# A change to a kernel

A Trainium2 kernel in raw Bass. Each change is traced through the code before it is run; then its result is given, and at the end why.

## The reference

~~~python
import numpy as np
import jax
import jax.numpy as jnp
def _softmax(x, axis=-1):
    return jax.nn.softmax(x, axis=axis)
def _gelu(x):
    return jax.nn.gelu(x, approximate=True)
def _silu(x):
    return jax.nn.silu(x)
def _sigmoid(x):
    return jax.nn.sigmoid(x)
def _layernorm(x, axis=-1, eps=1e-05):
    m = jnp.mean(x, axis=axis, keepdims=True)
    v = jnp.var(x, axis=axis, keepdims=True)
    return (x - m) / jnp.sqrt(v + eps)
def _scatter_add(tgt, idx, src, axis=0):
    return tgt.at[idx].add(src)
def _segment_sum(src, seg, n):
    return jax.ops.segment_sum(src, seg, n)
kernel_name = 'mk_sandwich_d1_jaxref_r4_96e569'
def setup_inputs(seed: int=0):
    np.random.seed(seed)
    _w = jnp.asarray
    def _L0_attn_setup():
        import jax, jax.numpy as jnp
        import numpy as np
        import math
        FRAME_SIZE = 144
        GAMMA = 0.5
        NUM_HEADS = 32
        def rotate_half(x):
            x1, x2 = jnp.split(x, 2, axis=-1)
            return jnp.concatenate([-x2, x1], axis=-1)
        def apply_rope(x, freqs):
            return x * jnp.cos(freqs) + rotate_half(x) * jnp.sin(freqs)
        def rope_freqs(length, dim):
            theta = 10000.0 ** (-jnp.arange(0, dim, 2, dtype=jnp.float32) / dim)
            f = jnp.arange(length, dtype=jnp.float32)[:, None] * theta[None, :]
            return jnp.concatenate([f, f], axis=-1)
        key = jax.random.key(seed)
        ks = jax.random.split(key, 9)
        B, T, C = (2, 512, 512)
        s = 0.02
        return {'hidden_states': jax.random.normal(ks[0], (B, T, C), jnp.float32), 'Wq': jax.random.normal(ks[1], (C, C), jnp.float32) * s, 'bq': jnp.zeros((C,), jnp.float32), 'Wk': jax.random.normal(ks[2], (C, C), jnp.float32) * s, 'bk': jnp.zeros((C,), jnp.float32), 'Wv': jax.random.normal(ks[3], (C, C), jnp.float32) * s, 'bv': jnp.zeros((C,), jnp.float32), 'Wo': jax.random.normal(ks[4], (C, C), jnp.float32) * s, 'bo': jnp.zeros((C,), jnp.float32)}
    _L0_attn_in = _L0_attn_setup()
    def _L0_ffn_setup():
        import jax, jax.numpy as jnp
        import numpy as np
        HIDDEN = 512
        INTER = 1408
        B, S = (2, 512)
        def _ternary(key, shape):
            return jax.random.randint(key, shape, -1, 2).astype(jnp.float32)
        key = jax.random.key(seed)
        ks = jax.random.split(key, 7)
        x = jax.random.normal(ks[0], (B, S, HIDDEN), dtype=jnp.float32)
        gate_w = _ternary(ks[1], (INTER, HIDDEN))
        up_w = _ternary(ks[2], (INTER, HIDDEN))
        down_w = _ternary(ks[3], (HIDDEN, INTER))
        gate_s = jax.random.uniform(ks[4], (INTER,), minval=0.01, maxval=0.1, dtype=jnp.float32)
        up_s = jax.random.uniform(ks[5], (INTER,), minval=0.01, maxval=0.1, dtype=jnp.float32)
        down_s = jax.random.uniform(ks[6], (HIDDEN,), minval=0.01, maxval=0.1, dtype=jnp.float32)
        return {'x': x, 'gate_w': gate_w, 'up_w': up_w, 'down_w': down_w, 'gate_s': gate_s, 'up_s': up_s, 'down_s': down_s}
    _L0_ffn_in = _L0_ffn_setup()
    _d = {'L0_attn_hidden_states': _L0_attn_in['hidden_states'], 'L0_attn_Wq': _L0_attn_in['Wq'], 'L0_attn_bq': _L0_attn_in['bq'], 'L0_attn_Wk': _L0_attn_in['Wk'], 'L0_attn_bk': _L0_attn_in['bk'], 'L0_attn_Wv': _L0_attn_in['Wv'], 'L0_attn_bv': _L0_attn_in['bv'], 'L0_attn_Wo': _L0_attn_in['Wo'], 'L0_attn_bo': _L0_attn_in['bo'], 'L0_ffn_gate_w': _L0_ffn_in['gate_w'], 'L0_ffn_up_w': _L0_ffn_in['up_w'], 'L0_ffn_down_w': _L0_ffn_in['down_w'], 'L0_ffn_gate_s': _L0_ffn_in['gate_s'], 'L0_ffn_up_s': _L0_ffn_in['up_s'], 'L0_ffn_down_s': _L0_ffn_in['down_s']}
    _x0 = _d['L0_attn_hidden_states']
    _d['L0_attn_hidden_states'] = jax.random.normal(jax.random.fold_in(jax.random.key(seed), 1), (16, 512, 512), dtype=_x0.dtype)
    del _x0
    return _d
def reference(L0_attn_hidden_states, L0_attn_Wq, L0_attn_bq, L0_attn_Wk, L0_attn_bk, L0_attn_Wv, L0_attn_bv, L0_attn_Wo, L0_attn_bo, L0_ffn_gate_w, L0_ffn_up_w, L0_ffn_down_w, L0_ffn_gate_s, L0_ffn_up_s, L0_ffn_down_s):
    def _L0_attn_ref(hidden_states, Wq, bq, Wk, bk, Wv, bv, Wo, bo):
        import jax, jax.numpy as jnp
        import numpy as np
        import math
        FRAME_SIZE = 144
        GAMMA = 0.5
        NUM_HEADS = 32
        def rotate_half(x):
            x1, x2 = jnp.split(x, 2, axis=-1)
            return jnp.concatenate([-x2, x1], axis=-1)
        def apply_rope(x, freqs):
            return x * jnp.cos(freqs) + rotate_half(x) * jnp.sin(freqs)
        def rope_freqs(length, dim):
            theta = 10000.0 ** (-jnp.arange(0, dim, 2, dtype=jnp.float32) / dim)
            f = jnp.arange(length, dtype=jnp.float32)[:, None] * theta[None, :]
            return jnp.concatenate([f, f], axis=-1)
        B, T, C = hidden_states.shape
        H = NUM_HEADS
        dh = C // H
        def split_heads(x):
            return x.reshape(B, T, H, dh).transpose(0, 2, 1, 3)
        q = split_heads(hidden_states @ Wq.T + bq)
        k = split_heads(hidden_states @ Wk.T + bk)
        v = split_heads(hidden_states @ Wv.T + bv)
        freqs_abs = rope_freqs(T, dh)[None, None]
        q = apply_rope(q, freqs_abs)
        k = apply_rope(k, freqs_abs)
        temporal_ids = jnp.floor((jnp.arange(T) // FRAME_SIZE).astype(jnp.float32) * GAMMA).astype(jnp.int32)
        n_temp = int(math.floor((T - 1) // FRAME_SIZE * GAMMA)) + 1
        freqs_temp = rope_freqs(n_temp, dh)[temporal_ids][None, None]
        q = apply_rope(q, freqs_temp)
        k = apply_rope(k, freqs_temp)
        scores = jnp.einsum('bhqd,bhkd->bhqk', q, k) / math.sqrt(dh)
        causal = jnp.tril(jnp.ones((T, T), dtype=bool))
        scores = jnp.where(causal[None, None], scores, -jnp.inf)
        weights = jax.nn.softmax(scores, axis=-1)
        out = jnp.einsum('bhqk,bhkd->bhqd', weights, v)
        out = out.transpose(0, 2, 1, 3).reshape(B, T, H * dh)
        return out @ Wo.T + bo
    def _L0_ffn_ref(x, gate_w, up_w, down_w, gate_s, up_s, down_s):
        import jax, jax.numpy as jnp
        import numpy as np
        HIDDEN = 512
        INTER = 1408
        B, S = (2, 512)
        def _ternary(key, shape):
            return jax.random.randint(key, shape, -1, 2).astype(jnp.float32)
        b, s, h = x.shape
        xf = x.reshape(b * s, h)
        g = jnp.einsum('th,ih->ti', xf, gate_w) * gate_s
        u = jnp.einsum('th,ih->ti', xf, up_w) * up_s
        hdn = jax.nn.silu(g) * u
        out = jnp.einsum('ti,hi->th', hdn, down_w) * down_s
        return out.reshape(b, s, -1)
    x = L0_attn_hidden_states
    x = x + _layernorm(_L0_attn_ref(_layernorm(x, axis=-1), L0_attn_Wq, L0_attn_bq, L0_attn_Wk, L0_attn_bk, L0_attn_Wv, L0_attn_bv, L0_attn_Wo, L0_attn_bo), axis=-1)
    x = x + _layernorm(_L0_ffn_ref(_layernorm(x, axis=-1), L0_ffn_gate_w, L0_ffn_up_w, L0_ffn_down_w, L0_ffn_gate_s, L0_ffn_up_s, L0_ffn_down_s), axis=-1)
    return x
_drawn_inputs = setup_inputs
def setup_inputs(seed=0):
    import zlib
    import numpy as np
    out = dict(_drawn_inputs(seed))
    spreads = {'L0_attn_bq': (0.0, 0.8),
     'L0_attn_bk': (0.0, 0.8),
     'L0_attn_bv': (0.0, 0.1),
     'L0_attn_bo': (0.0, 0.1)}
    factors = {}
    for name, (base, spread) in spreads.items():
        noise = np.random.default_rng([zlib.crc32(name.encode()), seed]).standard_normal(out[name].shape)
        drawn = base * np.exp(spread * noise) if base else spread * noise
        out[name] = jnp.asarray(drawn.astype(out[name].dtype))
    for name, factor in factors.items():
        out[name] = (out[name] * factor).astype(out[name].dtype)
    return out
~~~

## The kernel

This version passes the check below. Parts that the changes do not touch are left out, as marked.

~~~python
from contextlib import ExitStack
import numpy as np
import concourse.bass as bass
from concourse import mybir
F32 = mybir.dt.float32
F16 = mybir.dt.float16
I32 = mybir.dt.int32
ALU = mybir.AluOpType
ACT = mybir.ActivationFunctionType
AX = mybir.AxisListType
RMAX = bass.bass_isa.ReduceOp.max
P = 128
NB, T, C = 16, 512, 512
H, DH = 32, 16
NT = T // P
NC = C // P
INTER = 1408
# ... lines 18 to 21 left out
NG = H // HG
SLOT = 64
SHIFT_UNIT = 32768.0
NU = 5
def held(engine, value):
    return value if isinstance(value, int) else engine.to_reg(value)
def wait_if_any(engine, semaphore, value):
    if not isinstance(value, int) or value > 0:
        engine.wait_ge(semaphore, value)
SCALE_STEPS = 4
def power_of_two_scales(dve, nc, link, largest_all, power, scale, unscale, reduced):
    dve.wait_ge(reduced, 1)
    link(nc.vector.tensor_scalar(power, largest_all, 2.0 ** -60, 2.0 ** 60, ALU.max, ALU.min))
    link(nc.vector.tensor_scalar(power.bitcast(I32), power.bitcast(I32), EXPONENT_BITS, None, ALU.bitwise_and))
    link(nc.vector.reciprocal(scale, power))
# ... lines 37 to 43 stand in the diff
            return ctx.enter_context(nc.sbuf_tensor(name, shape, dt))
        def pb(name, shape, dt=F32):
            return ctx.enter_context(nc.psum_tensor(name, shape, dt))
        def sem(name):
            return ctx.enter_context(nc.semaphore(name))
        W = NC * C // 2
        shared = sb("shared", [P, 3 * NC * INTER])
        def part(first, words):
            return shared[:, first:first + words]
        out_hi = sb("out_hi", [P, NC, C], F16)
        out_lo = sb("out_lo", [P, NC, C], F16)
        w_hi = [part(n * W, W).bitcast(F16).rearrange("p (c o) -> p c o", c=NC) for n in range(3)] + [out_hi]
        w_lo = [part((3 + n) * W, W).bitcast(F16).rearrange("p (c o) -> p c o", c=NC) for n in range(3)] + [out_lo]
        xn = part(6 * W, NT * C).rearrange("p (t c) -> p t c", t=NT)
        xT_hi = part(8 * W, NC * T).bitcast(F16).rearrange("p (i c t) -> p i c t", i=2, c=NC)
        xT_lo = part(10 * W, NC * T).bitcast(F16).rearrange("p (i c t) -> p i c t", i=2, c=NC)
        biased = part(12 * W, 2 * T).rearrange("p (b t) -> p b t", b=2)
        turned = part(12 * W + 2 * T, T)
        roped = part(12 * W + 3 * T, 2 * T).rearrange("p (b t) -> p b t", b=2)
        half = part(12 * W + 5 * T, 2 * T).bitcast(F16).rearrange("p (b h t) -> p b h t", b=2, h=2)
        cos_sb = part(12 * W + 7 * T, T)
        sin_sb = part(12 * W + 8 * T, T)
# ... lines 66 to 70 left out
        ident16 = sb("ident16", [P, P], F16)
        causal = sb("causal", [P, T])
        neg_half = sb("neg_half", [P, NT])
        largest = sb("largest", [P, 8])
        largest_all = sb("largest_all", [P, 4])
# ... lines 76 to 80 left out
        xr = sb("xr", [P, NT, C])
        aT_hi = sb("aT_hi", [P, NC + 2, T], F16)
        aT_lo = sb("aT_lo", [P, NC + 2, T], F16)
        qT = sb("qT", [P, NC, 4, T], F16)
        kT = sb("kT", [P, NC, 4, T], F16)
# ... lines 86 to 91 left out
        shift = sb("shift", [P, NT, 2, 2, 2], F16)
        shift_rows = sb("shift_rows", [P, 2, T], F16)
        oT = sb("oT", [P, T])
        averaged = sb("averaged", [P, T])
        spread = sb("spread", [P, T])
# ... lines 97 to 114 left out
        xb16 = xb[:, :, :].bitcast(F16)
        NP = 24
        PIECE = 3 * NC * INTER // NP
        FIRST_PASS = 1
        SCALES_IN = FIRST_PASS + NP // 4
        SECOND_PASS = SCALES_IN + 1
        REST_IN = SECOND_PASS + NP // 4
        raw_piece = sb("raw_piece", [P, PIECE])
        split_piece = sb("split_piece", [P, 2, PIECE], F16)
        scales = sb("scales", [P, 2, NI])
        down_row = sb("down_row", [P, C])
        f_largest_pieces = sb("f_largest_pieces", [P, 3, NP // 3])
        f_largest = sb("f_largest", [P, 5])
        f_largest_all = sb("f_largest_all", [P, 5])
        f_power = sb("f_power", [P, 4])
        f_scale = sb("f_scale", [P, 4])
        f_unscale = sb("f_unscale", [P, 4])
        gate_scale = sb("gate_scale", [P, NI])
# ... lines 133 to 139 stand in the diff
        down_hi, down_lo = [part(k * G, G).bitcast(F16).rearrange("p (b c) -> p b c", b=NI) for k in (4, 5)]
        early, late = [probs[:, b, :, :, :].rearrange("p u j t -> p (u j t)") for b in range(2)]
        f_xn = early[:, 0:NT * C].rearrange("p (t c) -> p t c", t=NT)
        f_xT = early[:, NT * C:2 * NT * C].bitcast(F16).rearrange("p (h c t) -> p h c t", h=2, c=NC)
# ... lines 144 to 162 left out
        piece_in = sem("piece_in")
        piece_max = sem("piece_max")
        piece_hi = sem("piece_hi")
        piece_lo = sem("piece_lo")
        piece_rest = sem("piece_rest")
        piece_out = sem("piece_out")
        f_weights_in = sem("f_weights_in")
        f_tables_in = sem("f_tables_in")
# ... lines 171 to 177 stand in the diff
        f_xr_in = sem("f_xr_in")
        out_done = sem("out_done")
# ... lines 180 to 200 left out
        pads_out = sem("pads_out")
        weights_hi = sem("weights_hi")
# ... lines 203 to 208 stand in the diff
        x_in = sem("x_in")
        xr_in = sem("xr_in")
        x1_out = sem("x1_out")
# ... lines 212 to 214 left out
        offset_ready = sem("offset_ready")
        xn_ready = sem("xn_ready")
        xT_full = sem("xT_full")
# ... lines 218 to 226 left out
        qk_lo = sem("qk_lo")
        slots_out = sem("slots_out")
        q_in = sem("q_in")
        k_in = sem("k_in")
        v_full = sem("v_full")
# ... lines 232 to 259 left out
        x1_ready = sem("x1_ready")
# ... lines 261 to 271 left out
        V_OR_OUT = (("v", 1, 0), ("v", 2, 0), ("v", 3, 0), ("v", 0, 1), ("out", 0, -1), ("out", 1, -1), ("out", 2, -1),
                    ("out", 3, -1))
        TURNED = (("x", 2, 1), ("x", 3, 1), None, None, ("x", 0, 2), None, ("x", 1, 2), None)
# ... lines 275 to 296 left out
        USE_AT = {(kind, n): k for k, ((kind, n, _), _) in enumerate(BANK_USES)}
        def bank_of(kind, n):
            return BANK_USES[USE_AT[kind, n]][1]
        FREED_BY = {"qk": ((cosine_done, 8),), "v": ((v_read, NC),), "out": ((out_read, NT),),
                    "s": ((shift_read, NG),), "av": ((oT_ready, NG),), "x": ((xT_ready, NC),)}
        def exists(i):
            return not isinstance(i, int) or 0 <= i < NB
        def in_turn(kind, seq):
            return exists(seq) and not (kind == "x" and isinstance(seq, int) and seq == 0)
        def wait_for_bank(pe, i, kind, n):
            at = USE_AT[kind, n]
            bank = BANK_USES[at][1]
            for back in range(1, 2 * len(BANK_USES)):
                (was, m, owner), used = BANK_USES[(at - back) % len(BANK_USES)]
                seq = i + (at - back) // len(BANK_USES) + owner
                if used == bank and i + (at - back) // len(BANK_USES) >= -1 and in_turn(was, seq):
                    for semaphore, per in FREED_BY[was]:
                        pe.wait_ge(semaphore, per * seq + m + 1)
# ... lines 315 to 321 stand in the diff
            return k if off == 0 and 0 <= k < NP else None
        block = ctx.enter_context(nc.Block())
        @block.sync
        def _(sp):
            sp.dma_start(xn[:, :, :], x[0, :, :, :]).then_inc(x_in, 16)
# ... lines 327 to 332 left out
            sp.dma_start(xr[:, :, :], x[0, :, :, :]).then_inc(xr_in, 16)
            sp.dma_start(scales[:, 0, :], gate_s).then_inc(f_tables_in, 16)
            sp.dma_start(scales[:, 1, :], up_s).then_inc(f_tables_in, 16)
            sp.dma_start(down_row[:, :], down_s).then_inc(f_tables_in, 16)
            sp.wait_ge(padding, 4)
            for n in range(2):
# ... lines 339 to 344 stand in the diff
                halved, fetched = held(sp, 8 * i + n + 1), held(sp, 32 * (NC * i + ct))
                sp.wait_ge(qk_lo, halved)
                wait_if_any(sp, k_in if which else q_in, fetched)
                rows = slots[which, :, DH:SLOT, :].rearrange("jp (e d s) t -> e jp d (s t)", e=2, s=3)
                both_at, high_at = ((slice(0, 2 * T), slice(2 * T, 3 * T)), (slice(T, 3 * T), slice(0, T)))[which]
                for e in range(2):
                    part = slice(64 * e, 64 * e + 64)
                    sp.dma_start(rows[e][:, :, both_at], half[part, b, :, :]).then_inc(slots_out, 16)
                    sp.dma_start(rows[e][:, :, high_at], half[part, b, 0, :]).then_inc(slots_out, 16)
            def fetch_slots(i, n):
                ct, which = divmod(n, 2)
                dst, arrived = ((qT, q_in), (kT, k_in))[which]
                sp.wait_ge(slots_out, 64 * (8 * i + n + 1))
                if isinstance(i, int) and i == 0 and n < 2:
                    sp.wait_ge(pads_out, 64)
                for j in range(2):
                    sp.dma_start(dst[SLOT * j:SLOT * (j + 1), ct, :, :],
                                 slots[which, 4 * j:4 * j + 4, ROWS_OF[j], :].rearrange("p r t -> r p t")).then_inc(arrived, 16)
# ... lines 363 to 369 left out
            def send_weighed(i, g):
# ... lines 371 to 373 left out
                sp.dma_start(weighed[g // 2, g % 2, :, :], oT[:, :]).then_inc(weighed_out, 16)
            def fetch_sums(i, c):
# ... lines 376 to 378 left out
                heads = weighed[c, :, :, :].rearrange("g (h r) t -> (g h) r t", r=32)
                sp.dma_start(sums[:, :], heads[:, DH, :].rearrange("h (a k) -> h a k", k=8 * T // P)).then_inc(sums_in, 16)
            def send_recips(i, c):
# ... lines 382 to 384 left out
                sp.dma_start(recips[c], sums[:, :]).then_inc(recips_out, 16)
            def fetch_weighed(i, c):
                consumed = held(sp, NC * i + c)
                sp.wait_ge(recips_out, 16 * (NC * i + c + 1))
                wait_if_any(sp, aT_ready, consumed)
                heads = weighed[c, :, :, :].rearrange("g (h r) t -> (g h) r t", r=32)
# ... lines 391 to 416 stand in the diff
                    n, owner = QUERIES_KEYS[g - 1]
                    owner += (g - 1) // NG
                    if u == 4 and exists(i + (g - 1) // NG):
                        send_weighed(i + (g - 1) // NG, (g - 1) % NG)
                    if u == 1 and exists(i + owner):
                        send_slots(i + owner, n)
                    if u == 1 and g in SUMS_AT:
                        c, of = SUMS_AT[g]
                        if exists(i + of):
                            fetch_sums(i + of, c)
                    if u == 1 and g in FETCHED:
                        c, of = FETCHED[g]
                        if exists(i + of):
                            send_recips(i + of, c)
                    if u == 2 and exists(i + (g + 1) // NG):
                        place_shift(i + (g + 1) // NG, (g + 1) % NG)
                    if u == 3 and exists(i + owner):
                        fetch_slots(i + owner, n)
                    if u == 3 and g in FETCHED:
# ... lines 436 to 459 stand in the diff
                    sp.dma_start(f_xn[:, :, :], x1[i + 1, :, :, :]).then_inc(f_x_in, 16)
# ... lines 461 to 464 left out
                sp.dma_start(f_xr[:, :, :], x1[i, :, :, :]).then_inc(f_xr_in, 16)
            for i in range(-1, NB):
                body(i)
            sp.wait_ge(x1_out, 16)
            sp.wait_ge(av_full, NG * NB - 1)
            sp.dma_start(f_xn[:, :, :], x1[0, :, :, :]).then_inc(f_x_in, 16)
# ... lines 471 to 476 left out
            sp.wait_ge(x1_ready, NT * (NB - 1))
            sp.dma_start(x1[NB - 2, :, :, :], xr[:, :, :]).then_inc(x1_out, 16)
            sp.wait_ge(x1_out, 16 * (NB - 1))
            sp.dma_start(xr[:, :, :], x[NB - 1, :, :, :]).then_inc(xr_in, 16)
            sp.wait_ge(av_full, NG * NB)
            ffn_sequence(0, False)
            sp.wait_ge(x1_ready, NT * NB)
            sp.dma_start(x1[NB - 1, :, :, :], xr[:, :, :]).then_inc(x1_out, 16)
            sp.wait_ge(x1_out, 16 * NB)
# ... lines 486 to 492 left out
        def _(pool):
# ... lines 494 to 515 left out
            def turn(i, n, before):
                b = n % 2
                pool.wait_ge(*before)
# ... lines 519 to 550 left out
            def average(i, c):
                pool.wait_ge(averaged_in, 32 * (NC * i + c + 1))
                nc.gpsimd.tensor_tensor(averaged[:, :], averaged[:, :], spread[:, :], ALU.mult).then_inc(averaged_done, 1)
                return averaged_done, NC * i + c + 1
            def residual(i, t):
                if t == 0:
                    pool.wait_ge(xr_in, 16 * (i + 1))
                pool.wait_ge(projected_normed, NT * i + t + 1)
                nc.gpsimd.tensor_tensor(xr[:, t, :], xr[:, t, :], y[:, t, :], ALU.add).then_inc(x1_ready, 1)
                return x1_ready, NT * i + t + 1
            def body(i, before=None):
                for s in range(NS):
                    g, u = divmod(s, NU)
                    n, owner = QUERIES_KEYS[g]
                    ahead, due = divmod(s + AHEAD - NU, NS)
                    if u == 0 and exists(i + ahead):
                        before = shift_of_maxima(i + ahead, due // NU)
                    if u == 0 and exists(i + (g - 1) // NG):
                        before = mask(i + (g - 1) // NG, (g - 1) % NG, 3)
                    if u == 2 and exists(i + owner):
                        turn(i + owner, n, before)
                        before = add_turned(i + owner, n)
                    if u == 1 and g in AVERAGED:
                        c, of = AVERAGED[g]
                        if exists(i + of):
                            before = average(i + of, c)
# ... lines 577 to 591 stand in the diff
                    if s == ROOT1_AT and exists(i - 2):
                        before = inverse_root(i - 2, var1_ready, var1[:, :], rstd1[:, :], rstd1_ready,
                                              minus_mean1[:, :], offset1[:, :], offset1_ready)
                    if exists(i - 2):
                        for t in RESIDUAL_AT.get(s, ()):
# ... lines 597 to 608 stand in the diff
            mask(NB - 1, NG - 1, 3)
            inverse_root(NB - 2, var1_ready, var1[:, :], rstd1[:, :], rstd1_ready, minus_mean1[:, :], offset1[:, :],
# ... lines 611 to 627 left out
        def _(act):
            def high_of_x(i, c, bank):
                act.wait_ge(xT_full, NC * i + c + 1)
# ... lines 631 to 637 left out
            def read_v(i, ct):
                act.wait_ge(v_full, NC * i + ct + 1)
# ... lines 640 to 642 left out
            def normalise_x(i, t):
                if t == 0:
                    act.wait_ge(offset_ready, i + 1)
                nc.scalar.activation(xn[:, t, :], xn[:, t, :], ACT.Identity, bias=offset[:, t:t + 1],
# ... lines 647 to 652 left out
            def add_bias(i, n):
                ct, which = divmod(n, 2)
# ... lines 655 to 657 left out
            def high_of_roped(i, n):
                if isinstance(i, int) and i == 0 and n < 2:
                    act.wait_ge(pads_out, 64)
                wait_if_any(act, slots_out, 64 * (8 * i + n - 1))
# ... lines 662 to 677 left out
            def body(i):
                for s in range(NS):
                    g, u = divmod(s, NU)
                    n, owner = QUERIES_KEYS[g]
                    if u == 2:
                        if exists(i + (g + 1) // NG):
                            read_shift(i + (g + 1) // NG, (g + 1) % NG)
                        if exists(i + owner):
                            add_bias(i + owner, n)
                    if u == 0:
                        kind, ct, of = V_OR_OUT[g - 1]
                        of += (g - 1) // NG
                        if kind == "v" and exists(i + of):
                            read_v(i + of, ct)
                    if u == 3:
                        if exists(i + (g - 1) // NG):
                            read_weighed(i + (g - 1) // NG, (g - 1) % NG)
                        if TURNED[g]:
                            kind, c, of = TURNED[g]
                            if in_turn(kind, i + of):
                                high_of_x(i + of, c, bank_of(kind, c))
                    if exists(i):
                        exponential(i, g, u)
                    if u == 4 and exists(i + owner):
                        high_of_roped(i + owner, n)
                    if u == 3 and g in AVERAGED:
                        c, of = AVERAGED[g]
                        if exists(i + of):
                            high_of_attention(i + of, c)
                    if exists(i + 2):
                        for t in NORMALISE_AT.get(s, ()):
                            normalise_x(i + 2, t)
# ... lines 710 to 721 stand in the diff
                act.wait_ge(piece_in, 16 * (NP + m + 1))
# ... lines 723 to 733 stand in the diff
                    nc.scalar.activation(f_xT_hi[:, c, :], gu[:, X_BANK[c], :], ACT.Copy).then_inc(f_hiT_done, 1)
            def ffn_sequence(i, last):
# ... lines 736 to 763 left out
            body(-1)
            act.wait_ge(setup_done, 4)
            for i in range(NB):
                body(i)
# ... lines 768 to 777 left out
        def _(dve):
# ... lines 779 to 783 left out
            def largest_weight(n):
                dve.wait_ge(weights_in[n], 16)
                nc.vector.tensor_reduce(largest[:, n:n + 1], staged[:, n, :, :], AX.XY, ALU.max,
                                        apply_absolute_value=True)
            def scale_weights():
                dve.wait_ge(tables_in, 64)
                setup(nc.vector.tensor_reduce(largest[:, 4:8], bias_columns_sb[:, :, :], AX.X, ALU.max,
                                              apply_absolute_value=True))
# ... lines 792 to 797 stand in the diff
                nc.vector.tensor_scalar(exp_scale[:, :], unscale[:, 0:1], unscale[:, 1:2], DH ** -0.5,
                                        ALU.mult, ALU.mult)
# ... lines 800 to 813 left out
            def statistics_of_x(i, t):
                arrived = held(dve, 16 * (i + 1))
                dve.wait_ge(consts, 7)
                dve.wait_ge(x_in, arrived)
                nc.vector.bn_stats(stats[:, t, :], xn[:, t, :]).then_inc(ln1_step, 1)
# ... lines 819 to 838 left out
            def cosine(i, n):
                ct, which = divmod(n, 2)
                wait_if_any(dve, qk_lo, 8 * i + n - 1)
# ... lines 842 to 844 left out
            def low_of_roped(i, n):
                dve.wait_ge(qk_hi, 8 * i + n + 1)
                nc.vector.tensor_tensor(half[:, n % 2, 1, :], roped[:, n % 2, :], half[:, n % 2, 0, :],
                                        ALU.subtract).then_inc(qk_lo, 1)
            def maxima(i, n):
                g, u = divmod(n, NU)
# ... lines 851 to 855 left out
                for pair, qt, at in QUERIES_OF_UNIT[u]:
                    for j in range(2):
                        scores = mx[:, 2 * (n % 2) + j, at:at + P * (qt + 1)]
                        last = nc.vector.tensor_tensor_reduce(
                            out=scores, in0=scores, in1=causal[:, T - P * (qt + 1):T], scale=1.0, scalar=-3e38,
                            op0=ALU.add, op1=ALU.max, accum_out=row_max[:, g % 2, qt, pair, j:j + 1])
                last.then_inc(mx_read, 1)
            def bias_of_projected(i, t):
                dve.wait_ge(out_full, NT * i + t + 1)
                if t == 0:
                    wait_if_any(dve, x1_ready, NT * i)
# ... lines 867 to 879 left out
            def body(i):
                for s in range(NS):
                    g, u = divmod(s, NU)
                    if u == 0:
                        kind, n, owner = V_OR_OUT[g - 1]
                        owner += (g - 1) // NG
                        if kind == "out" and exists(i + owner):
# ... lines 887 to 891 left out
                    if u == 4 and TURNED[g]:
                        kind, c, owner = TURNED[g]
                        if in_turn(kind, i + owner):
                            low_of_x(i + owner, c, bank_of(kind, c))
                    ahead, n = divmod(s + AHEAD, NS)
# ... lines 897 to 916 left out
                    m = piece_at(i, s, PIECE_MAX, FIRST_PASS)
                    if m is not None:
                        largest_of_piece(m)
                    m = piece_at(i, s, PIECE_LO, SECOND_PASS)
                    if m is not None:
# ... lines 922 to 935 stand in the diff
                            statistics_of_projected(i + of, t)
# ... lines 937 to 943 left out
            def largest_of_piece(m):
                n, k = divmod(m, NP // 3)
                dve.wait_ge(piece_in, 16 * (m + 1))
                nc.vector.tensor_reduce(f_largest_pieces[:, n, k:k + 1], raw_piece[:, :], AX.X, ALU.max,
                                        apply_absolute_value=True).then_inc(piece_max, 1)
            def collect_largest():
                dve.wait_ge(f_tables_in, 48)
                dve.wait_ge(piece_max, NP)
# ... lines 952 to 960 stand in the diff
                ffn_setup(nc.vector.tensor_scalar(bound, bound, f_largest_all[:, 1:2], f_largest_all[:, 4:5], ALU.mult, ALU.mult))
                ffn_setup(nc.vector.tensor_scalar(bound, bound, float(C), 2.0 ** -60, ALU.mult, ALU.max))
# ... lines 963 to 969 left out
                nc.vector.tensor_scalar(down_row[:, :], down_row[:, :], f_unscale[:, 2:3], f_unscale[:, 3:4], ALU.mult,
                                        ALU.mult).then_inc(f_setup_done, 1)
# ... lines 972 to 977 stand in the diff
                dve.wait_ge(f_x_in, 16 * (i + 1))
# ... lines 979 to 993 left out
            def finish(i, part):
                if part == 0:
# ... lines 996 to 999 left out
                elif part == 1:
# ... lines 1001 to 1004 left out
                elif part == 2:
# ... lines 1006 to 1011 left out
                elif part == 3:
# ... lines 1013 to 1076 left out
            body(-1)
            dve.wait_ge(setup_done, 4)
            for i in range(NB):
                body(i)
# ... lines 1081 to 1095 left out
        def _(pe):
# ... lines 1097 to 1148 left out
            def turn_x(i, c, bank):
# ... lines 1150 to 1153 left out
                last.then_inc(xT_full, 1)
# ... lines 1155 to 1168 left out
            def project_v(i, ct, owner, part):
# ... lines 1170 to 1179 left out
                if part == 1:
                    last.then_inc(v_full, 1)
            def project_out(i, t, owner, part):
# ... lines 1183 to 1185 left out
                if t == 0:
                    pe.wait_ge(aT_ready, NC * seq + 2 * part + 2)
# ... lines 1188 to 1193 left out
            def body(i):
                for s in range(NS):
                    g, u = divmod(s, NU)
                    ahead, n = divmod(s + AHEAD, NS)
                    if exists(i + ahead):
                        maxima(i + ahead, n)
                    if exists(i):
                        transposed_scores(i, s)
                    n, owner = QUERIES_KEYS[g]
                    if u == 1 and exists(i + (g + 1) // NG):
                        turn_shift(i + (g + 1) // NG, (g + 1) % NG)
                    if u < 2 and exists(i + owner):
                        project_queries_keys(i, n, owner, u)
                    if u == 2:
                        if exists(i + (g - 1) // NG):
                            weigh(i + (g - 1) // NG, (g - 1) % NG)
                        if TURNED[g]:
                            kind, c, owner = TURNED[g]
                            if in_turn(kind, i + owner):
                                wait_for_bank(pe, i, kind, c)
                                turn_x(i + owner, c, bank_of(kind, c))
                    if u >= 3:
                        kind, n, owner = V_OR_OUT[g]
                        if exists(i + owner):
                            (project_v if kind == "v" else project_out)(i, n, owner, u - 3)
# ... lines 1219 to 1279 left out
            pe.wait_ge(f_setup_done, 2)
            pe.wait_ge(f_weights_in, 48)
            any_rest = pe.alloc_register("any_rest")
            pe.reg_load(any_rest, has_rest[0:1, 0:1].bitcast(I32))
# ... lines 1284 to 1302 left out
def by_tile(a):
    halves = a.reshape(a.shape[:-1] + (NC, 4, 2, 2, DH // 2))
    return np.ascontiguousarray(np.moveaxis(halves, (-4, -3, -2), (-2, -3, -4)).reshape(a.shape))
def by_partition(a, tiles):
    return np.ascontiguousarray(a.reshape(tiles, P, -1).transpose(1, 0, 2))
def kernel(**inputs):
# ... lines 1309 to 1313 left out
    for n in "qkvo":
# ... lines 1315 to 1317 left out
        if n == "o":
            arrays[f"b{n}"] = np.ascontiguousarray(np.broadcast_to(b, (P, C)))
# ... lines 1320 to 1323 left out
    arrays["gateT"] = by_partition(get["ffn_gate_w"].T, NC)
    arrays["upT"] = by_partition(get["ffn_up_w"].T, NC)
    arrays["downT"] = by_partition(get["ffn_down_w"].T, NI)
    arrays["gate_s"] = np.ascontiguousarray(get["ffn_gate_s"].reshape(NI, P).T)
    arrays["up_s"] = np.ascontiguousarray(get["ffn_up_s"].reshape(NI, P).T)
    arrays["down_s"] = np.ascontiguousarray(np.broadcast_to(get["ffn_down_s"], (P, C)))
    nc = bacc.Bacc("TRN2", target_bir_lowering=False, num_devices=1)
    ap = {n: nc.dram_tensor(n, a.shape, mybir.dt.from_np(a.dtype), kind="ExternalInput").ap() for n, a in arrays.items()}
    x1 = nc.dram_tensor("x1", (NB, P, NT, C), F32, kind="Internal").ap()
    out = nc.dram_tensor("out", (NB, P, NT, C), F32, kind="ExternalOutput").ap()
# ... lines 1334 to 1341 stand in the diff
~~~

## The check

Each version is built for the chip and then run in the instruction-level simulator with its race detector on. The run must end, and the outputs must be finite and agree with the reference within bounds. A version can fail by a data race, a semaphore race, a deadlock, NaN or inf, wrong values, a read of memory that it has not written, or a refusal by the build. The simulator fills memory that was never written with NaN and refuses most reads of bytes that still belong to an earlier tile.

## Change 1, to the kernel above

~~~diff
--- before.py
+++ after.py
@@ -37,7 +37,7 @@
     link(nc.vector.tensor_scalar(scale, scale, 4.0, None, ALU.mult))
     link(nc.vector.tensor_scalar(unscale, power, 0.25, None, ALU.mult))
 def sandwich(nc, x, wT, bias_row, bias_columns, rope_cos, rope_sin, gateT, upT, downT, gate_s, up_s, down_s, slots, weighed,
-             recips, halves, x1, out):
+             recips, tops, f_tops, halves, x1, out):
     ctx = ExitStack()
     with ctx:
         def sb(name, shape, dt=F32):
@@ -133,7 +133,6 @@
         up_scale = sb("up_scale", [P, NI])
         rest_pieces = sb("rest_pieces", [P, 3, NP // 3])
         rest = sb("rest", [P, 3])
-        rest_all = sb("rest_all", [P, 3])
         has_rest = sb("has_rest", [P, 1])
         G = NC * INTER // 2
         gate_hi, gate_lo, up_hi, up_lo = [part(k * G, G).bitcast(F16).rearrange("p (c i) -> p c i", c=NC) for k in range(4)]
@@ -171,7 +170,10 @@
         f_largest_ready = sem("f_largest_ready")
         f_largest_reduced = sem("f_largest_reduced")
         rest_ready = sem("rest_ready")
-        rest_reduced = sem("rest_reduced")
+        f_largest_out = sem("f_largest_out")
+        f_largest_in = sem("f_largest_in")
+        rest_out = sem("rest_out")
+        rest_in = sem("rest_in")
         f_setup_step = sem("f_setup_step")
         f_setup_done = sem("f_setup_done")
         f_x_in = sem("f_x_in")
@@ -203,6 +205,8 @@
         tables_in = sem("tables_in")
         consts = sem("consts")
         largest_ready = sem("largest_ready")
+        largest_out = sem("largest_out")
+        largest_in = sem("largest_in")
         largest_reduced = sem("largest_reduced")
         setup_step = sem("setup_step")
         setup_done = sem("setup_done")
@@ -315,7 +319,7 @@
                     return
         X_BANK = [(2 * ((NI - 2) % 2) + c) % 4 for c in range(NC)]
         raws = [w.rearrange("p c i -> p (c i)") for w in (gateT, upT, downT)]
-        PIECE_LOAD, PIECE_MAX, PIECE_HI, PIECE_LO, PIECE_OUT, PIECE_REST = 2, 8, 6, 8, 9, 11
+        PIECE_LOAD, PIECE_MAX, PIECE_HI, PIECE_LO, PIECE_OUT, PIECE_REST = 4, 8, 9, 13, 14, 18
         def piece_at(i, s, offset, first_body):
             at = s - offset
             k, off = divmod(NS * (i - first_body) + at, 2 * NU)
@@ -339,6 +343,10 @@
                 for first in (0, SLOT):
                     sp.dma_start(slots[n, :, first:first + DH, :].rearrange("jp r t -> r jp t"),
                                  half[0:DH, n, 0:1, :].broadcast_to([DH, 8, T])).then_inc(pads_out, 16)
+            sp.wait_ge(largest_ready, 1)
+            sp.dma_start(tops, largest[:, 0:4]).then_inc(largest_out, 16)
+            sp.wait_ge(largest_out, 16)
+            sp.dma_start(spread[:, :], tops.rearrange("(o p) n -> o (p n)", o=1).broadcast_to([P, 4 * P])).then_inc(largest_in, 16)
             def send_slots(i, n):
                 ct, which = divmod(n, 2)
                 b = n % 2
@@ -391,26 +399,6 @@
                 of_head = recips[c].rearrange("(h o a) k -> h o (a k)", h=8, o=1)
                 sp.dma_start(spread[:, :], of_head.broadcast_to([8, DH, T])).then_inc(averaged_in, 16)
                 sp.dma_start(averaged[:, :], heads[:, 0:DH, :]).then_inc(averaged_in, 16)
-            def load_piece(m):
-                n, k = divmod(m % NP, NP // 3)
-                if m < NP:
-                    wait_if_any(sp, piece_max, m)
-                else:
-                    sp.wait_ge(piece_max, NP)
-                    wait_if_any(sp, piece_rest, m - NP)
-                sp.dma_start(raw_piece[:, :], raws[n][:, PIECE * k:PIECE * (k + 1)]).then_inc(piece_in, 16)
-            def store_piece(m):
-                n, k = divmod(m, NP // 3)
-                sp.wait_ge(piece_lo, m + 1)
-                sp.dma_start(halves[n, :, :, PIECE * k:PIECE * (k + 1)], split_piece[:, :, :]).then_inc(piece_out, 16)
-            def load_ffn_weights():
-                sp.wait_ge(piece_out, 16 * NP)
-                sp.wait_ge(v_full, NC * NB)
-                sp.wait_ge(qk_lo, 8 * NB)
-                sp.wait_ge(slots_out, 64 * 8 * NB)
-                for n in range(3):
-                    sp.dma_start(part(2 * n * G, 2 * G).bitcast(F16).rearrange("p (h e) -> p h e", h=2),
-                                 halves[n]).then_inc(f_weights_in, 16)
             def body(i):
                 for s in range(NS):
                     g, u = divmod(s, NU)
@@ -436,24 +424,6 @@
                         c, of = FETCHED[g]
                         if exists(i + of):
                             fetch_weighed(i + of, c)
-                    for first_body, pass_at in ((FIRST_PASS, 0), (SECOND_PASS, NP)):
-                        m = piece_at(i, s, PIECE_LOAD, first_body)
-                        if m is not None:
-                            load_piece(pass_at + m)
-                    m = piece_at(i, s, PIECE_OUT, SECOND_PASS)
-                    if m is not None:
-                        store_piece(m)
-                    if i == NB - 1 and s == 18:
-                        load_ffn_weights()
-                    if s == 9 and exists(i + 2):
-                        sp.wait_ge(xT_full, NC * (i + 2))
-                        sp.dma_start(xn[:, :, :], x[i + 2, :, :, :]).then_inc(x_in, 16)
-                    if s == 14 and exists(i - 2):
-                        sp.wait_ge(x1_ready, NT * (i - 1))
-                        sp.dma_start(x1[i - 2, :, :, :], xr[:, :, :]).then_inc(x1_out, 16)
-                    if s == 19 and exists(i - 2) and exists(i - 1):
-                        sp.wait_ge(x1_out, 16 * (i - 1))
-                        sp.dma_start(xr[:, :, :], x[i - 1, :, :, :]).then_inc(xr_in, 16)
             def ffn_sequence(i, last):
                 if not last:
                     sp.wait_ge(f_xT_full, NC * (i + 1))
@@ -577,15 +547,6 @@
                     if u == 4 and exists(i):
                         for m in range(3):
                             before = mask(i, g, m)
-                    if i == SCALES_IN and s == 14:
-                        pool.wait_ge(f_largest_ready, 1)
-                        nc.gpsimd.partition_all_reduce(f_largest_all[:, 0:5], f_largest[:, 0:5], P, RMAX).then_inc(
-                            f_largest_reduced, 1)
-                        before = f_largest_reduced, 1
-                    if i == REST_IN and s == 24:
-                        pool.wait_ge(rest_ready, 1)
-                        nc.gpsimd.partition_all_reduce(rest_all[:, :], rest[:, :], P, RMAX).then_inc(rest_reduced, 1)
-                        before = rest_reduced, 1
                     if s == ROOT_AT and exists(i + 2):
                         before = inverse_root(i + 2, var_ready, var[:, :], rstd[:, :], rstd_ready,
                                               minus_mean[:, :], offset[:, :], offset_ready)
@@ -597,12 +558,10 @@
                             before = residual(i - 2, t)
             inverse_root(0, var_ready, var[:, :], rstd[:, :], rstd_ready,
                                               minus_mean[:, :], offset[:, :], offset_ready)
-            pool.wait_ge(largest_ready, 1)
-            nc.gpsimd.partition_all_reduce(largest_all[:, :], largest[:, 0:4], P, RMAX).then_inc(largest_reduced, 1)
             def ffn_root(i, ready, v, out, done):
                 pool.wait_ge(ready, i + 1)
                 nc.gpsimd.tensor_tensor(out, v, neg_half[:, :], ALU.pow).then_inc(done, 1)
-            body(-1, (largest_reduced, 1))
+            body(-1, (offset_ready, 1))
             body(0, (roped_done, 6))
             for i in range(1, NB):
                 body(i)
@@ -710,12 +669,61 @@
                     if exists(i - 2):
                         for t in NORMALISE1_AT.get(s, ()):
                             normalise_projected(i - 2, t)
-                    m = piece_at(i, s, PIECE_REST, SECOND_PASS)
-                    if m is not None:
-                        rest_of_piece(m)
+                    if s == 9 and exists(i + 2):
+                        act.wait_ge(xT_full, NC * (i + 2))
+                        act.dma_start(xn[:, :, :], x[i + 2, :, :, :]).then_inc(x_in, 16)
+                    if s == 15 and exists(i - 2):
+                        act.wait_ge(x1_ready, NT * (i - 1))
+                        act.dma_start(x1[i - 2, :, :, :], xr[:, :, :]).then_inc(x1_out, 16)
+                    if s == 24 and exists(i - 2) and exists(i - 1):
+                        act.wait_ge(x1_out, 16 * (i - 1))
+                        act.dma_start(xr[:, :, :], x[i - 1, :, :, :]).then_inc(xr_in, 16)
                     m = piece_at(i, s, PIECE_HI, SECOND_PASS)
                     if m is not None:
                         high_of_piece(m)
+                    m = piece_at(i, s, PIECE_OUT, SECOND_PASS)
+                    if m is not None:
+                        store_piece(m)
+                    for first_body, pass_at in ((FIRST_PASS, 0), (SECOND_PASS, NP)):
+                        m = piece_at(i, s, PIECE_LOAD, first_body)
+                        if m is not None:
+                            load_piece(pass_at + m)
+                    if i == SCALES_IN and s == 14:
+                        act.wait_ge(f_largest_ready, 1)
+                        act.dma_start(f_tops[0], f_largest[:, :]).then_inc(f_largest_out, 16)
+                    if i == SCALES_IN and s == 19:
+                        act.wait_ge(f_largest_out, 16)
+                        act.dma_start(raw_piece[:, 0:5 * P], f_tops[0].rearrange("(o p) n -> o (p n)", o=1).broadcast_to(
+                            [P, 5 * P])).then_inc(f_largest_in, 16)
+                    if i == REST_IN and s == 26:
+                        act.wait_ge(rest_ready, 1)
+                        act.dma_start(f_tops[1, :, 0:3], rest[:, :]).then_inc(rest_out, 16)
+                    if i == REST_IN and s == 31:
+                        act.wait_ge(rest_out, 16)
+                        act.dma_start(raw_piece[:, 0:5 * P], f_tops[1].rearrange("(o p) n -> o (p n)", o=1).broadcast_to(
+                            [P, 5 * P])).then_inc(rest_in, 16)
+                    if i == NB - 1 and s in (19, 21, 24):
+                        load_ffn_weights((19, 21, 24).index(s))
+            def load_piece(m):
+                n, k = divmod(m % NP, NP // 3)
+                if m < NP:
+                    wait_if_any(act, piece_max, m)
+                else:
+                    act.wait_ge(piece_max, NP)
+                    wait_if_any(act, piece_lo, m - NP)
+                act.dma_start(raw_piece[:, :], raws[n][:, PIECE * k:PIECE * (k + 1)]).then_inc(piece_in, 16)
+            def store_piece(m):
+                n, k = divmod(m, NP // 3)
+                act.wait_ge(piece_lo, m + 1)
+                act.dma_start(halves[n, :, :, PIECE * k:PIECE * (k + 1)], split_piece[:, :, :]).then_inc(piece_out, 16)
+            def load_ffn_weights(n):
+                if n == 0:
+                    act.wait_ge(piece_out, 16 * NP)
+                    act.wait_ge(v_full, NC * NB)
+                    act.wait_ge(qk_lo, 8 * NB)
+                    act.wait_ge(slots_out, 64 * 8 * NB)
+                act.dma_start(part(2 * n * G, 2 * G).bitcast(F16).rearrange("p (h e) -> p h e", h=2),
+                              halves[n]).then_inc(f_weights_in, 16)
             def high_of_piece(m):
                 n = m // (NP // 3)
                 act.wait_ge(f_setup_done, 1)
@@ -723,11 +731,6 @@
                 wait_if_any(act, piece_out, 16 * m)
                 nc.scalar.activation(split_piece[:, 0, :], raw_piece[:, :], ACT.Copy,
                                      scale=f_scale[:, n:n + 1]).then_inc(piece_hi, 1)
-            def rest_of_piece(m):
-                n, k = divmod(m, NP // 3)
-                act.wait_ge(piece_lo, m + 1)
-                nc.scalar.activation(raw_piece[:, :], split_piece[:, 1, :], ACT.Abs,
-                                     accum_out=rest_pieces[:, n, k:k + 1]).then_inc(piece_rest, 1)
             def ffn_high_of_x(i, channel_tiles):
                 for c in channel_tiles:
                     act.wait_ge(f_xT_full, NC * i + c + 1)
@@ -792,6 +795,9 @@
                 setup(nc.vector.tensor_scalar(largest[:, 4:8], largest[:, 4:8], 1.0 / C, None, ALU.mult))
                 nc.vector.tensor_tensor(largest[:, 0:4], largest[:, 0:4], largest[:, 4:8],
                                         ALU.max).then_inc(largest_ready, 1)
+                dve.wait_ge(largest_in, 16)
+                nc.vector.tensor_reduce(largest_all[:, :], spread[:, :].rearrange("p (q n) -> p n q", n=4), AX.X,
+                                        ALU.max).then_inc(largest_reduced, 1)
                 power_of_two_scales(dve, nc, setup, largest_all[:, :], power[:, :], scale[:, :],
                                     unscale[:, :], largest_reduced)
                 assert steps[0] > SCALES_AT
@@ -922,14 +928,20 @@
                         low_of_piece(m)
                     if i == SCALES_IN and s == 12:
                         collect_largest()
-                    if i == SCALES_IN and s == 32:
+                    m = piece_at(i, s, PIECE_REST, SECOND_PASS)
+                    if m is not None:
+                        rest_of_piece(m)
+                    if i == SCALES_IN and s == 28:
                         scale_ffn_weights()
-                    if i == REST_IN and s == 16:
+                    if i == SCALES_IN and s == 33:
+                        scale_hidden()
+                    if i == REST_IN and s == 24:
                         dve.wait_ge(piece_rest, NP)
                         nc.vector.tensor_reduce(rest[:, :], rest_pieces[:, :, :], AX.X, ALU.max).then_inc(rest_ready, 1)
                     if i == REST_IN and s == 36:
-                        dve.wait_ge(rest_reduced, 1)
-                        nc.vector.tensor_reduce(has_rest[:, :], rest_all[:, :], AX.X, ALU.max).then_inc(f_setup_done, 1)
+                        dve.wait_ge(rest_in, 16)
+                        rests = raw_piece[:, 0:5 * P].rearrange("p (q n) -> p n q", n=5)[:, 0:3, :]
+                        nc.vector.tensor_reduce(has_rest[:, :], rests, AX.XY, ALU.max).then_inc(f_setup_done, 1)
                     if s in STATISTICS1_AT:
                         t, of = STATISTICS1_AT[s]
                         if exists(i + of):
@@ -952,9 +964,18 @@
                 nc.vector.tensor_reduce(f_largest[:, 3:4], scales[:, 0, :], AX.X, ALU.max, apply_absolute_value=True)
                 nc.vector.tensor_reduce(f_largest[:, 4:5], scales[:, 1, :], AX.X, ALU.max, apply_absolute_value=True)
                 nc.vector.tensor_reduce(f_largest[:, 0:3], f_largest_pieces[:, :, :], AX.X, ALU.max).then_inc(f_largest_ready, 1)
+            def rest_of_piece(m):
+                n, k = divmod(m, NP // 3)
+                dve.wait_ge(piece_lo, m + 1)
+                nc.vector.tensor_reduce(rest_pieces[:, n, k:k + 1], split_piece[:, 1, :], AX.X, ALU.max,
+                                        apply_absolute_value=True).then_inc(piece_rest, 1)
             def scale_ffn_weights():
+                dve.wait_ge(f_largest_in, 16)
+                nc.vector.tensor_reduce(f_largest_all[:, :], raw_piece[:, 0:5 * P].rearrange("p (q n) -> p n q", n=5), AX.X,
+                                        ALU.max).then_inc(f_largest_reduced, 1)
                 power_of_two_scales(dve, nc, ffn_setup, f_largest_all[:, 0:3], f_power[:, 0:3], f_scale[:, 0:3],
                                     f_unscale[:, 0:3], f_largest_reduced)
+            def scale_hidden():
                 bound = f_power[:, 3:4]
                 ffn_setup(nc.vector.tensor_scalar(bound, f_largest_all[:, 0:1], f_largest_all[:, 3:4], float(C), ALU.mult,
                                                   ALU.mult))
@@ -972,6 +993,7 @@
             def low_of_piece(m):
                 n = m // (NP // 3)
                 dve.wait_ge(piece_hi, m + 1)
+                wait_if_any(dve, piece_rest, m)
                 nc.vector.scalar_tensor_tensor(split_piece[:, 1, :], raw_piece[:, :], f_scale[:, n:n + 1], split_piece[:, 0, :],
                                                ALU.mult, ALU.subtract).then_inc(piece_lo, 1)
             def ffn_variance_of_x(i):
@@ -1334,8 +1356,11 @@
     slots = nc.dram_tensor("slots", (2, 8, SLOT + DH, T), F16, kind="Internal").ap()
     weighed = nc.dram_tensor("weighed", (NC, 2, P, T), F32, kind="Internal").ap()
     recips = nc.dram_tensor("recips", (NC, P, 8 * T // P), F32, kind="Internal").ap()
+    tops = nc.dram_tensor("tops", (P, 4), F32, kind="Internal").ap()
+    f_tops = nc.dram_tensor("f_tops", (2, P, 5), F32, kind="Internal").ap()
     halves = nc.dram_tensor("halves", (3, P, 2, NC * INTER), F16, kind="Internal").ap()
     sandwich(nc, ap["x"], [ap[f"w{n}T"] for n in "qkvo"], ap["bo"], ap["bias_columns"], ap["rope_cos"], ap["rope_sin"],
-             ap["gateT"], ap["upT"], ap["downT"], ap["gate_s"], ap["up_s"], ap["down_s"], slots, weighed, recips, halves, x1, out)
+             ap["gateT"], ap["upT"], ap["downT"], ap["gate_s"], ap["up_s"], ap["down_s"], slots, weighed,
+             recips, tops, f_tops, halves, x1, out)
     r = run_bass_kernel_spmd(nc, [arrays], core_ids=[0])
     return r.results[0]["out"].transpose(0, 2, 1, 3).reshape(NB, T, C)
~~~

### Trace

1. The hunks in order.
 - `sandwich` gains the DRAM names `tops` and `f_tops`.
 - `rest_all` goes.
 - `rest_reduced` is replaced by `f_largest_out`, `f_largest_in`, `rest_out` and `rest_in`; `largest_out` and `largest_in` are new.
 - The PIECE offsets become 4, 8, 9, 13, 14, 18.
 - SP setup stores `largest[:, 0:4]` to `tops` and broadcasts it into `spread`.
 - SP loses `load_piece`, `store_piece`, `load_ffn_weights` and the x, x1 and xr transfers.
 - Pool loses three `partition_all_reduce` calls, and body(-1) starts from `(offset_ready, 1)`.
 - ACT gains those DMAs plus the `f_tops` round trips through `raw_piece`, and loses `rest_of_piece`.
 - DVE gains the three final reductions, `rest_of_piece`, `scale_hidden` and a `piece_rest` wait in `low_of_piece`.
 - The host makes `tops` (P,4) and `f_tops` (2,P,5).

2. Setup maxima. SP waits `largest_ready` 1, writes `tops`, waits `largest_out` 16, then fills `spread`. Flat element p*4+n reaches 512 columns, and `spread` is [P, 512]. The view "p (q n) -> p n q" with n=4 reduces 128 values into [P,4], so the shapes agree. DVE waits `largest_in` 16 and raises `largest_reduced`, for which `power_of_two_scales` waits. Can SP stall DVE? `largest_ready` needs `weights_in` and `tables_in`; their loads are in omitted lines, but nothing printed makes them follow this SP wait. The first overwrite of `spread`, in `fetch_weighed`, waits `recips_out` 16, which stands behind attention and so behind these scales.

3. Pool's starting wait. `turn` does `pool.wait_ge(*before)`. `inverse_root(0, ...)` is passed `offset_ready`, and ACT's `normalise_x` expects i+1, so value 1 is reached by the instruction just before body(-1). The changed pair is satisfiable.

4. x, x1 and xr from ACT. At i=-1, s=9 the wait is `xT_full` 4, from sequence 0 in setup. At i=0 it is 8: PE turns ("x",3,1) at s=7, and ACT's own `high_of_x` needs it at s=8. At i=14, `exists(16)` is false. So `xn` is refilled only after its transposes.
 The x1 store is at s=15 with `x1_ready` NT*(i-1). It needs `normalise_projected(i-2, 3)` to be earlier on ACT. NORMALISE1_AT and RESIDUAL_AT are omitted, so this place cannot be closed fully.
 The xr reload at s=24 waits `x1_out` 16*(i-1): 16 at i=2, 224 at i=15. SP's tail store of x1[14] waits `x1_ready` 60, whose residual needs `xr_in` 240, raised by ACT's load at i=15 after `x1_out` 224. Increments from the two queues are therefore chained, and the wait for 240 cannot be met by a mixture.

5. First piece pass. NS is 40, so piece k loads at step 10k+4 of bodies 1 to 6 and is reduced at 10k+8. Load k waits `piece_max` k, reached at 10k-2. Piece 23 loads at body 6 s=34 and is reduced at s=38. No cycle appears.

6. Second pass, bodies 8 onward: load 10k+4, high 10k+9, low 10k+13, store and next load 10k+14, rest 10k+18. Load m+1 waits `piece_lo` m+1, raised one step earlier, so both readers of `raw_piece` have finished. High m+1 waits `piece_out` 16*(m+1). Low m+1 follows that high and waits `piece_rest` m+1, so neither store nor rest still reads its half. Low 23 falls in body 14 s=3, rest 23 at s=8, and the collection at s=24 waits for 24. All counts agree.

7. Scale round trip. `f_largest` is filled at body 7 s=12. ACT stores all five columns to `f_tops[0]` at s=14 and loads 640 words into `raw_piece` at s=19; PIECE is 16896/24 = 704, so it fits. DVE reduces at s=28.
 Does the load at body 8 s=4 race that read? It waits only `piece_max` 24 directly. In the same step, however, `high_of_roped` runs earlier on ACT and waits `slots_out` 64 * (8 * i + n - 1). That covers the query/key piece two places back, belonging to g=6. Its send waits `qk_lo` from a DVE subtraction after step 28. The Trainium skill describes DVE's queue as strict FIFO, so the chain orders the reduction before the load.

8. Split of the scale function. `power_of_two_scales` waits `f_largest_reduced` 1, and `scale_hidden` follows at s=33 of the same body with `f_setup_done` raised at its end. High 0 at body 8 s=9 waits 1; has_rest makes it 2. Replacing an absolute sum by an absolute maximum keeps the zero or nonzero test.

9. Rest round trip. ACT at body 14 s=26 runs `act.dma_start(f_tops[1, :, 0:3], rest[:, :])`. At s=31 it broadcasts the whole of `f_tops[1]`, shape (P,5), into `raw_piece[:, 0:5 * P]`. Who writes `f_tops[1, :, 3:5]`? The tensor is Internal, and the only other store names `f_tops[0]`. No printed line writes those 256 words. The broadcast therefore reads never-written DRAM on every schedule, and NaN fill lands in columns 3 and 4 of each group of five.
 Does it reach a result? `[:, 0:3, :]` limits the reduction to the written columns, and `raw_piece` is not read afterwards in the printed code. The values are harmless arithmetically; the DMA read itself is not covered.

10. FFN weight loads at i=15, s=19, 21, 24. The waits are `piece_out` 384, `v_full` 64, `qk_lo` 128 and `slots_out` 8192, all once at n=0, and ACT program order carries them to the other two. `read_v` at s=15 already needs `v_full` 64. The former SP place at s=18 implies the last slots are sent by s=16, before ACT's wait. No new cycle shows.

11. Weighing. Ordering, counts and shapes hold where printed. Two doubts remain: omitted step tables around s=15, and the certain read of `f_tops[1, :, 3:5]` before any write. The second occurs on every schedule, and the check names reads of never-written memory as a failure, although the DVE view discards those columns. The forecast is a failure for that read, with real uncertainty whether a DMA copy of unused words is reported.

Verdict before the run: it reads memory that it has not written, or goes out of bounds (chance of passing: 45 in 100).

### Result

The version produced NaN or inf.

~~~text
NonfiniteError: f_tops has 32768 nan elements, 40%
~~~

## Trying a fix

Step 9 found it: the broadcast of `f_tops[1]` spans P x 5P = 81920 elements, and its unwritten columns 3 and 4 give 128 x 256 = 32768 NaN, the message's 40%. Storing those columns too closes the read and keeps the five-column layout.

~~~diff
--- before.py
+++ after.py
@@ -699,6 +699,7 @@
                         act.wait_ge(rest_ready, 1)
                         act.dma_start(f_tops[1, :, 0:3], rest[:, :]).then_inc(rest_out, 16)
+                        act.dma_start(f_tops[1, :, 3:5], rest[:, 0:2]).then_inc(rest_out, 16)
                     if i == REST_IN and s == 31:
-                        act.wait_ge(rest_out, 16)
+                        act.wait_ge(rest_out, 32)
                         act.dma_start(raw_piece[:, 0:5 * P], f_tops[1].rearrange("(o p) n -> o (p n)", o=1).broadcast_to(
                             [P, 5 * P])).then_inc(rest_in, 16)
~~~

The two stores write disjoint columns and together cover `f_tops[1]`; the wait for 32 is their whole total, so neither can be missing when the broadcast starts. `f_tops[0]` and `tops` are already stored in full. The DVE view still drops the filler columns. What remains is a fault after body 14 that the NaN hid, such as an ordering fault in the FFN weight loads at body 15 or the tail; that is the main risk. Chance of passing: 80 in 100.

The patched version passed the check.

The run confirms that writing the two spare columns ends the NaN; the patched version was not run on a chip. The patch ends the read of unwritten words by filling them. The kernel's results are the same with or without it, so it only quiets the check. It costs one small extra transfer, which copies maxima into columns that the reduction drops. Another place is the broadcast at `s == 31`, which could read three columns, with the DVE view narrowed to match; but three columns out of rows of five are strided, so in `f_tops[1]` `(p n)` would no longer be one contiguous run. The risk feared for the weight loads at body 15 did not show.

## Why change 1 failed

The deciding rule is the check's: memory that was never written holds NaN, and the message shows the NaN counted in the DMA's source, so slicing the columns away later does not help.

By the code only the checker objects: a chip would copy arbitrary bytes and discard them. The passing kernel kept `rest` on chip, in `partition_all_reduce` into `rest_all`, so no DRAM padding existed.

The trace in hindsight. The forecast had the right cause in step 9, and the run settles step 11's doubt whether unused words are reported. Only the verdict's class differs: the report is of NaN, the fill of those words, and not of a read of unwritten memory as such. Step 4 left the x1 store at s=15 open on omitted tables, and step 10 inferred slot timing from the removed s=18 place. Step 7's chain uses `high_of_roped` and rests partly on the omitted `QUERIES_KEYS`. The patched version keeps these parts and passed in the simulator, which does not settle them for a chip.

To carry over. When data is rerouted through a DRAM scratch tensor, compare the words that its stores write with the words that each later DMA reads; under this check a later slice does not excuse unwritten words in the DMA's source.
